# A change to a kernel

A Trainium2 kernel in Tile for eight cores. Each change is traced through the code before it is run; then its result is given, and at the end why.

## The inputs

From the reference program:

~~~python
kernel_name = 'mk_adaln_d1_jaxref_r8_c11021'
~~~

The reference program's inputs, by name, type and shape, before any split over the cores:

~~~text
L0_attn_hidden_states: bfloat16 [16, 256, 128]
L0_attn_Wq: bfloat16 [128, 128]
L0_attn_Wk: bfloat16 [128, 128]
L0_attn_Wv: bfloat16 [128, 128]
L0_attn_Wg: bfloat16 [128, 128]
L0_attn_Wo: bfloat16 [128, 128]
L0_attn_sk_w1: bfloat16 [128, 16]
L0_attn_sk_w2: bfloat16 [16, 256]
L0_attn_sk_b2: bfloat16 [256]
L0_attn_sv_w1: bfloat16 [128, 16]
L0_attn_sv_w2: bfloat16 [16, 256]
L0_attn_sv_b2: bfloat16 [256]
L0_attn_gnorm_w: bfloat16 [32]
L0_ffn_router_ln_w: bfloat16 [128]
L0_ffn_router_ln_b: bfloat16 [128]
L0_ffn_router_w: bfloat16 [128, 8]
L0_ffn_router_b: bfloat16 [8]
L0_ffn_exp_ln_w: bfloat16 [8, 128]
L0_ffn_exp_ln_b: bfloat16 [8, 128]
L0_ffn_w1: bfloat16 [8, 128, 512]
L0_ffn_b1: bfloat16 [8, 512]
L0_ffn_w2: bfloat16 [8, 512, 128]
L0_ffn_b2: bfloat16 [8, 128]
L0_ffn_out_ln_w: bfloat16 [128]
L0_ffn_out_ln_b: bfloat16 [128]
L0_c: bfloat16 [16, 128]
L0_wmod: bfloat16 [128, 768]
~~~

## The kernel

This version passes the check below. Parts that the changes do not touch are left out, as marked.

~~~python
import numpy as np
import ml_dtypes
import concourse.bass as bass
from concourse import mybir
BF = mybir.dt.bfloat16
F32 = mybir.dt.float32
ALU = mybir.AluOpType
AF = mybir.ActivationFunctionType
AX = mybir.AxisListType
ALL = ("core_a", "core_b", "hbm")
GROUPS = [list(range(8))]
EPS = 1e-5
# ... lines 13 to 32 left out
def kernel(tc, ins, outs):
    nc = tc.nc
    with nc.allow_low_precision(reason="bf16 matmul operands"):
        _body(tc, nc, {k.replace("L0_", ""): v[(slice(None),) * len(v.shape)] for k, v in ins.items()}, outs[0][:, :, :])
def _body(tc, nc, I, out):
    V, S, G, T, SP = nc.vector, nc.scalar, nc.gpsimd, nc.tensor, nc.sync
    consts = nc.inline_tensor(_tables(), name="tabs")
    from contextlib import ExitStack
    with ExitStack() as es:
        W = es.enter_context(tc.tile_pool(name="w", bufs=1))
        P = es.enter_context(tc.tile_pool(name="p", bufs=2))
# ... lines 44 to 46 left out
        def ps_h(name, dt=F32, n=512):
            return PS.tile([128, n], dt, name=name, tag="h", bufs=2)
        def ps_m(name, dt=F32, n=512):
            return PS.tile([128, n], dt, name=name, tag="a1", bufs=3)
        def ps_b(b, name, dt=F32, n=512):
            return PS.tile([128, n], dt, name=name, tag="a%d" % b, bufs=3)
        S.preload_act_table_set("natural_log_exp_and_others")
# ... lines 54 to 59 left out
        trig, tri, ident, ones = tab[:, 0:512], tab[:, 512:640], tab[:, 640:768], tab[:, 768:896]
        wmod = W.tile([128, 768], BF, name="wmod")
        lw1 = W.tile([128, 32], BF, name="lw1")
        lw2 = W.tile([32, 512], BF, name="lw2")
        b2bc = W.tile([128, 512], BF, name="b2bc")
        wts = {n: W.tile([128, 128], BF, name=n) for n in ("Wq", "Wk", "Wo")}
        vgw = W.tile([128, 256], BF, name="vgw")
        w1raw = W.tile([128, 512], BF, name="w1raw")
        b1row = W.tile([1, 512], BF, name="b1row")
        wr = W.tile([128, 8], BF, name="wr")
        brow = W.tile([1, 8], BF, name="brow")
        b2e = W.tile([8, 128], BF, name="b2e")
# ... lines 72 to 74 left out
        x2 = W.tile([128, 4, 128], BF, name="x2")
        warm = W.tile([128, 512], BF, name="warm")
        V.memset(warm[:].bitcast(F32), 0.0)
        V.memset(lw2[:], 0.0)
        SP.dma_start(x[:], xsrc.rearrange("b (j p) d -> p (b j) d", p=128))
        S.dma_start(Rc[:], I["c"])
        S.dma_start(tab[:, 512:896], consts[:, 512:896])
        SP.dma_start(wmod[:], I["wmod"])
        SP.dma_start(wts["Wk"][:], I["attn_Wk"])
        S.dma_start(wts["Wq"][:], I["attn_Wq"])
        SP.dma_start(lw1[:, 0:16], I["attn_sk_w1"])
        SP.dma_start(lw1[:, 16:32], I["attn_sv_w1"])
        S.dma_start(tab[:, 0:512], consts[:, 0:512])
        SP.dma_start(lw2[0:16, 0:256], I["attn_sk_w2"])
        SP.dma_start(lw2[16:32, 256:512], I["attn_sv_w2"])
        SP.dma_start(b2bc[:, 0:256], I["attn_sk_b2"].unsqueeze(0).broadcast_to([128, 256]))
        SP.dma_start(b2bc[:, 256:512], I["attn_sv_b2"].unsqueeze(0).broadcast_to([128, 256]))
        SP.dma_start(vgw[:, 0:128], I["attn_Wv"])
        SP.dma_start(vgw[:, 128:256], I["attn_Wg"])
        G.dma_start(Re[0:1, :], I["ffn_exp_ln_w"])
        G.dma_start(Re[1:2, :], I["ffn_exp_ln_b"])
        G.dma_start(w1raw[:], I["ffn_w1"][0])
        G.dma_start(b1row[:], I["ffn_b1"])
        G.dma_start(R[0:1, :].rearrange("a (r i) -> a r i", r=4), I["attn_gnorm_w"].unsqueeze(0).unsqueeze(0).broadcast_to([1, 4, 32]))
        G.dma_start(R[1:2, :], I["ffn_router_ln_w"].unsqueeze(0))
        G.dma_start(R[2:3, :], I["ffn_router_ln_b"].unsqueeze(0))
        SP.dma_start(wr[:], I["ffn_router_w"])
        SP.dma_start(brow[:], I["ffn_router_b"].unsqueeze(0))
        SP.dma_start(wts["Wo"][:], I["attn_Wo"])
        SP.dma_start(x2[:].rearrange("p (b j) d -> p b (j d)", b=2), xsrc.rearrange("b (p j) d -> p b (j d)", p=128))
        SP.dma_start(olnw[:], I["ffn_out_ln_w"].unsqueeze(0).broadcast_to([128, 128]))
        SP.dma_start(olnb[:], I["ffn_out_ln_b"].unsqueeze(0).broadcast_to([128, 128]))
        SP.dma_start(b2e[:], I["ffn_b2"])
        w2src = I["ffn_w2"].rearrange("e (p c) h -> p e (c h)", c=4)
        w2v = w2[:].rearrange("p e c h -> p e (c h)")
        SP.dma_start(w2v[:, 0:4, :], w2src[:, 0:4, :])
        SP.dma_start(w2v[:, 4:8, :], w2src[:, 4:8, :])
        epsc = W.tile([128, 1], F32, name="epsc")
        V.memset(epsc[:], EPS)
        onec = W.tile([128, 1], F32, name="onec")
        V.memset(onec[:], 1.0)
        mhalf = W.tile([128, 8], F32, name="mhalf")
        V.memset(mhalf[:], -0.5)
        o128 = W.tile([128, 128], BF, name="o128")
        V.memset(o128[:], 1.0 / 128)
        kz = W.tile([128, 2, 4, 256], BF, name="kz")
        V.memset(kz[:].bitcast(F32), 0.0)
        wvz = W.tile([128, 4, 512], BF, name="wvz")
        V.memset(wvz[:].bitcast(F32), 0.0)
        def warmup(n):
# ... lines 125 to 136 stand in the diff
            return S.activation(dst, l[:], AF.Exp, scale=-0.5)
        def rsqrt_pool(dst, var, nm, n):
            l = P.tile([128, n], F32, name="ve_" + nm)
            V.tensor_scalar(l[:], var, EPS, None, ALU.add)
            G.tensor_tensor(dst, l[:], mhalf[:, 0:n], ALU.pow)
        warmup(8)
        st1 = W.tile([128, 4, 6], F32, name="st1")
        mv1 = W.tile([128, 4, 2], F32, name="mv1")
        for j in range(4):
            V.bn_stats(st1[:, j, :], x[:, j, :])
        for j in range(4):
            V.bn_aggr(mv1[:, j, :], st1[:, j, :])
        colp = ps_h("colp")
        T.matmul(colp[:, 0:2], Rc[:], ident[0:2, 0:2], start=True, stop=True)
# ... lines 151 to 153 left out
        rsqrt_act(rs1[:], mv1[:, :, 1], "rs1", 4)
        ec = W.tile([128, 2], F32, name="ec")
        S.activation(ec[:], ccol[:], AF.Exp, scale=-1.0)
        V.tensor_scalar(ec[:], ec[:], 1.0, None, ALU.add)
        rc = W.tile([128, 2], F32, name="rc")
        V.reciprocal(rc[:], ec[:])
        sc = W.tile([128, 2], BF, name="sc")
        V.tensor_tensor(sc[:], ccol[:], rc[:], ALU.mult)
        xh = W.tile([128, 4, 128], BF, name="xh")
        for j in range(4):
            V.tensor_scalar(xh[:, j, :], x[:, j, :], mv1[:, j, 0:1], rs1[:, j : j + 1], ALU.subtract, ALU.mult)
        modp = ps_h("modp")
        for m in range(2):
            T.matmul(modp[:, 2 * m : 2 * m + 2], wmod[:, 128 * m : 128 * m + 128], sc[:], start=True, stop=True)
# ... lines 168 to 170 left out
        V.tensor_scalar(ca[:], modp[:, 2:4], 1.0, None, ALU.add)
        hT = W.tile([128, 512], BF, name="hT")
        for b in range(2):
            xT = ps_b(b, "xT", BF)
            for j in range(2):
                T.transpose(xT[:, 128 * j : 128 * j + 128], xh[:, 2 * b + j, :], ident)
            hs = hT[:, 256 * b : 256 * b + 256]
            if b == 0:
                S.activation(hs, xT[:, 0:256], AF.Identity, bias=sa[:, b : b + 1], scale=ca[:, b : b + 1])
            else:
                V.tensor_scalar(hs, xT[:, 0:256], ca[:, b : b + 1], sa[:, b : b + 1], ALU.mult, ALU.add)
        sw = {}
        for n in ("Wk", "Wq"):
            sw[n] = W.tile([128, 128], BF, name=n + "s")
            d = sw[n][:].rearrange("p (h u i) -> p h u i", h=4, u=2)
            s_ = wts[n][:].rearrange("p (h u i) -> p h u i", h=4, u=2)
            G.tensor_copy(d[:, :, 0, :], s_[:, :, 1, :])
            G.tensor_copy(d[:, :, 1, :], s_[:, :, 0, :])
        w1Tp = ps_h("w1Tp", BF)
        T.transpose(w1Tp[0:32, 0:128], lw1[:], ident)
        w1T = W.tile([32, 128], BF, name="w1T")
        V.tensor_copy(w1T[:], w1Tp[0:32, 0:128])
        wskvp = ps_h("wskvp")
        T.matmul(wskvp[:], w1T[:], lw2[:], start=True, stop=True)
        wskv = W.tile([128, 512], BF, name="wskv")
        S.copy(wskv[:], wskvp[:])
# ... lines 197 to 229 stand in the diff
        w1a = W.tile([128, 8, 512], BF, name="w1a")
        modb = W.tile([128, 2, 4, 128], F32, name="modb")
        gg = W.tile([128, 2, 2, 128], F32, name="gg")
        wob = W.tile([128, 2, 128], BF, name="wob")
        oA = W.tile([128, 2, 128], F32, name="oA")
        oB = W.tile([128, 2, 128], F32, name="oB")
        xB = W.tile([128, 4, 128], F32, name="xB")
# ... lines 237 to 291 stand in the diff
            lo = P.tile([128, 2, 128], F32, name="glo" + nm)
            G.tensor_scalar(lo[:], src, -0.25, None, ALU.min)
            ge = P.tile([128, 2, 128], F32, name="gge" + nm)
            G.tensor_scalar(ge[:], src, 0.0, None, ALU.is_ge)
# ... lines 296 to 319 stand in the diff
                G.tensor_tensor(oA[:, b, :], olnw[:], gg[:, b, 1, :], ALU.mult)
# ... lines 321 to 335 stand in the diff
            V.tensor_copy(rb[:], rbp[:, 0:8])
            V.tensor_tensor(rb[:], rb[:], rbp[:, 8:16], ALU.add)
        x1 = W.tile([128, 4, 128], F32, name="x1")
        xhT = W.tile([128, 4, 128], BF, name="xhT")
        wgt = W.tile([128, 4, 8], F32, name="wgt")
        acc = W.tile([128, 4, 128], F32, name="acc")
# ... lines 342 to 560 stand in the diff
        for b in range(2):
            j0 = 2 * b
            xs = slice(j0, j0 + 2)
            rhs = xhT[:, xs, :]
            has = {}
            def first(e):
                ha = has[e] = P.tile([128, 4, 256], BF, name="ha", bufs=6)
                for cp in range(2):
                    hp = ps_b(1 if (b == 1 and e % 2 and e > 2) else 0, "hp")
                    for c in range(2):
                        T.matmul(hp[:, 256 * c : 256 * c + 256], w1a[:, e, 128 * (2 * cp + c) : 128 * (2 * cp + c) + 128], rhs, start=True, stop=True)
                    gelu_set(S.activation(ha[:, 2 * cp : 2 * cp + 2, :], hp[:].rearrange("p (c t) -> p c t", c=2), AF.Gelu))
            def second(e):
                ep = ps_h("ep")
# ... lines 575 to 577 left out
                for j in range(2):
                    V.scalar_tensor_tensor(acc[:, j0 + j, :], ep[:, 128 * j : 128 * j + 128], wgt[:, j0 + j, e : e + 1], acc[:, j0 + j, :], ALU.mult, ALU.add)
            first(0)
            for e in range(8):
                if e < 7:
                    first(e + 1)
# ... lines 584 to 586 left out
            for j in range(2):
                V.bn_stats(st4[:, j, :], acc[:, j0 + j, :])
                V.bn_aggr(mv4[:, j, :], st4[:, j, :])
            ve = P.tile([128, 2], F32, name="ve")
            V.tensor_scalar(ve[:], mv4[:, :, 1], EPS, None, ALU.add)
            rs4 = P.tile([128, 2], F32, name="rs4")
            G.tensor_tensor(rs4[:], ve[:], mhalf[:, 0:2], ALU.pow)
            f1 = P.tile([128, 2, 128], F32, name="f1")
            for j in range(2):
                V.scalar_tensor_tensor(f1[:, j, :], acc[:, j0 + j, :], mv4[:, j, 0:1], oA[:, b, :], ALU.subtract, ALU.mult)
                V.scalar_tensor_tensor(fin[:, j0 + j, :], f1[:, j, :], rs4[:, j : j + 1], xB[:, j0 + j, :], ALU.mult, ALU.add)
        with tc.collective(replica_groups=GROUPS, shared_outs=[every[:]], sems=2) as cc:
            for b in range(2):
                xs = slice(2 * b, 2 * b + 2)
                inc = cc.remote_dma_broadcast_einops(
                    every[:, :, xs, :].rearrange("p r j d -> p r (j d)"),
                    fin[:, xs, :].rearrange("p j d -> p (j d)"),
                    remote_sem=cc.sems[b],
                    repeat="R p f -> S p R f",
                )
                cc.wait_inc(cc.sems[b], inc, acquire=[every[:, :, xs, :]])
# ... lines 608 to 610 left out
~~~

## The check

Each version is built for the chip and then run in the instruction-level simulator with its race detector on. The run must end, and the outputs must be finite and agree with the reference within bounds. A version can fail by a data race, a semaphore race, a deadlock, NaN or inf, wrong values, a read of memory that it has not written, or a refusal by the build. The simulator fills memory that was never written with NaN and refuses most reads of bytes that still belong to an earlier tile. Tile gives a tile its slot at its first write; tiles of one tag take their slots in the order in which the code first writes them, while other ready work may be reordered; a deadlock over slots is found when the kernel is built. The race detector takes semaphore waits and drains, with what follows from them, as order. Queue order serves between TensorE's matmuls and transposes, except in the row-tile case below; on another engine it does not order a compute instruction's write after an earlier compute instruction's read, whatever the distance. It also counts as data races, when nothing orders them, two engines on one PSUM bank and 32-partition quadrant, reads included; two matmuls from different row tiles of one tiling mode into one bank and quadrant; and two Pool instructions in which different Q7 cores both read or both write the same 16 partitions, the cores being counted from each operand's start partition. A wait on an engine's compute instruction covers its earlier compute instructions. Most reads of SBUF or PSUM bytes last written under another tensor's name are refused, padding included.

## Change 1, to the kernel above

~~~diff
--- before.py
+++ after.py
@@ -125,12 +125,6 @@
             wp_ = ps_h("warm")
             for _ in range(n):
                 T.matmul(wp_[:], warm[:, 0:128], warm[:], start=True, stop=True)
-        def keepwarm(n, after):
-            wp_ = ps_h("warm")
-            for i_ in range(n):
-                m_ = T.matmul(wp_[:], warm[:, 0:128], warm[:], start=True, stop=True)
-                if i_ == 0:
-                    tc.add_manual_dep(m_.ins, after.ins.name, mybir.DependencyInfo(mybir.DependencyClass.Sync, mybir.DependencyReason.DATA), reason="clock")
         def rsqrt_act(dst, var, nm, n):
             l = P.tile([128, n], F32, name="ln_" + nm)
             S.activation(l[:], var, AF.Ln, bias=epsc[:])
@@ -197,33 +191,7 @@
         qr = W.tile([128, 2, 256], BF, name="qr")
         wkv = W.tile([128, 4, 512], BF, name="wkv")
         E32P, E32N = float(np.exp(32.0)), float(np.exp(-32.0))
-        def rope(b):
-            hs = hT[:, 256 * b : 256 * b + 256]
-            pr = {}
-            for n in ("Wk", "Wq"):
-                pp = ps_b(b, n + "p")
-                T.matmul(pp[:, 0:256], wts[n][:], hs, start=True, stop=True)
-                T.matmul(pp[:, 256:512], sw[n][:], hs, start=True, stop=True)
-                kk = P.tile([128, 2, 256], BF, name=n + "r")
-                V.tensor_tensor(kk[:], pp[:].rearrange("p (u t) -> p u t", u=2), trig.rearrange("p (u t) -> p u t", u=2), ALU.mult)
-                pr[n] = kk
-            kk = pr["Wk"]
-            for h in range(4):
-                r = slice(32 * h, 32 * h + 32)
-                V.tensor_tensor(kz[r, b, h, :], kk[r, 0, :], kk[r, 1, :], ALU.add)
-            V.tensor_tensor(qr[:, b, :], pr["Wq"][:, 0, :], pr["Wq"][:, 1, :], ALU.add)
-        def slots(b):
-            for j in (2 * b, 2 * b + 1):
-                sp = ps_h("sp")
-                T.matmul(sp[:], hT[:, 128 * j : 128 * j + 128], wskv[:], start=True, stop=False)
-                T.matmul(sp[:], o128[:], b2bc[:], start=False, stop=True)
-                wr_ = P.tile([128, 512], BF, name="wkvr")
-                S.activation(wr_[:], sp[:], AF.Exp)
-                V.tensor_scalar(wkv[:, j, :], wr_[:], E32P, E32N, ALU.min, ALU.max)
-        rope(0)
-        slots(0)
         exps = []
-        lastb0 = []
         col = W.tile([128, 7], F32, name="col")
         vv = W.tile([128, 4, 128], BF, name="vv")
         sg = W.tile([128, 4, 128], BF, name="sg")
@@ -237,55 +205,47 @@
         wrs = W.tile([128, 8], F32, name="wrs")
         rb = W.tile([128, 8], F32, name="rb")
         identf = W.tile([128, 128], F32, name="identf")
-        def bg_columns():
+        def columns():
             colp2 = ps_h("colp2")
             T.matmul(colp2[:, 0:3], R[:], ident[0:3, 0:3], start=True, stop=True)
             for ch in range(2):
                 T.matmul(colp2[:, 5 + ch : 6 + ch], b2bc[:, 256 + 128 * ch : 384 + 128 * ch], o128[:, 0:1], start=True, stop=True)
             V.tensor_copy(col[:, 0:3], colp2[:, 0:3])
             V.tensor_copy(col[:, 5:7], colp2[:, 5:7])
-        def bg_wv():
-            for ch in range(2):
-                sp = ps_h("svT")
-                T.matmul(sp[:], wskv[:, 256 + 128 * ch : 384 + 128 * ch], hT[:], start=True, stop=True)
-                wr_ = P.tile([128, 512], BF, name="wvr")
-                S.activation(wr_[:], sp[:], AF.Exp, bias=col[:, 5 + ch : 6 + ch])
-                for u in range(2):
-                    r = slice(64 * u, 64 * u + 64)
-                    V.tensor_scalar(wvz[r, 2 * ch + u, :], wr_[r, :], E32P, E32N, ALU.min, ALU.max)
-        def bg_w1():
+            V.tensor_scalar(won[:], wts["Wo"][:], col[:, 0:1], None, ALU.mult)
+        wvr = {}
+        def svT(ch):
+            sp = ps_h("svT")
+            T.matmul(sp[:], wskv[:, 256 + 128 * ch : 384 + 128 * ch], hT[:], start=True, stop=True)
+            wvr[ch] = P.tile([128, 512], BF, name="wvr")
+            S.activation(wvr[ch][:], sp[:], AF.Exp, bias=col[:, 5 + ch : 6 + ch])
+        def wvclip(ch):
+            for u in range(2):
+                r = slice(64 * u, 64 * u + 64)
+                V.tensor_scalar(wvz[r, 2 * ch + u, :], wvr[ch][r, :], E32P, E32N, ALU.min, ALU.max)
+        Me = W.tile([128, 128], BF, name="Me")
+        dg = W.tile([128, 128], BF, name="dg")
+        upt = {}
+        def w1col():
             cep = ps_h("cep")
             T.matmul(cep[:, 0:2], Re[:], ident[0:2, 0:2], start=True, stop=True)
             ce = W.tile([128, 2], F32, name="ce")
             V.tensor_copy(ce[:], cep[:, 0:2])
             drow = W.tile([128, 1], F32, name="drow")
             V.tensor_tensor(drow[:], ce[:, 1:2], ce[:, 0:1], ALU.subtract)
-            Me = W.tile([128, 128], BF, name="Me")
+            V.tensor_scalar(dg[:], ident, ce[:, 0:1], None, ALU.mult)
             V.tensor_scalar(Me[:], ones, drow[:], 1.0 / 128, ALU.mult, ALU.mult)
-            dg = W.tile([128, 128], BF, name="dg")
-            V.tensor_scalar(dg[:], ident, ce[:, 0:1], None, ALU.mult)
-            up = ps_h("up")
+        def w1up():
+            up = upt[0] = ps_h("up")
             T.matmul(up[:], dg[:], w1raw[:], start=True, stop=False)
             T.matmul(up[:], Me[:], w1raw[:], start=False, stop=False)
             T.matmul(up[:], o128[0:1, :], b1row[:], start=False, stop=True)
+        def w1send():
             w1own = W.tile([128, 512], BF, name="w1own")
-            S.copy(w1own[:].rearrange("p (c i) -> p i c", c=4), up[:].rearrange("p (i c) -> p i c", c=4))
+            S.copy(w1own[:].rearrange("p (c i) -> p i c", c=4), upt[0][:].rearrange("p (i c) -> p i c", c=4))
             with tc.collective(replica_groups=GROUPS, shared_outs=[w1a[:]], sems=1) as cc:
                 inc = cc.remote_dma_broadcast_einops(w1a[:], w1own[:], remote_sem=cc.sems[0], repeat="R p f -> S p R f")
                 cc.wait_inc(cc.sems[0], inc, acquire=[w1a[:]])
-        def bg_vg(b):
-            vg = ps_h("vg")
-            for j in range(2):
-                T.matmul(vg[:, 256 * j : 256 * j + 256], hT[:, 256 * b + 128 * j : 256 * b + 128 * j + 128], vgw[:], start=True, stop=True)
-            vgv = vg[:].rearrange("p (j u d) -> p j u d", j=2, u=2)
-            S.copy(vv[:, 2 * b : 2 * b + 2, :], vgv[:, :, 0, :])
-            e1 = P.tile([128, 2, 128], F32, name="e1")
-            S.activation(e1[:], vgv[:, :, 1, :], AF.Exp, scale=-1.0)
-            e2 = P.tile([128, 2, 128], F32, name="e2")
-            S.activation(e2[:], e1[:], AF.Ln, bias=onec[:])
-            e3 = P.tile([128, 2, 128], F32, name="e3")
-            exps.append(S.activation(e3[:], e2[:], AF.Exp, scale=-1.0))
-            V.tensor_tensor(sg[:, 2 * b : 2 * b + 2, :], e3[:], vgv[:, :, 1, :], ALU.mult)
         def gate(dst, src, nm):
             hi = P.tile([128, 2, 128], F32, name="ghi" + nm)
             G.tensor_scalar(hi[:], src, 0.25, None, ALU.max)
@@ -296,24 +256,21 @@
             G.tensor_tensor(hi[:], hi[:], lo[:], ALU.subtract)
             G.tensor_tensor(hi[:], hi[:], ge[:], ALU.mult)
             G.tensor_tensor(dst, hi[:], lo[:], ALU.add)
-        scb = W.tile([128, 2, 128], BF, name="scb")
-        def bg_ga():
+        won = W.tile([128, 128], BF, name="won")
+        def mpa():
             mp = ps_h("mpa")
             for b in range(2):
-                V.tensor_scalar(scb[:, b, :], ones, sc[:, b : b + 1], None, ALU.mult)
                 T.matmul(mp[:, 128 * b : 128 * b + 128], scb[:, b, :], wmod[:, 256:384], start=True, stop=True)
             S.copy(modb[:, :, 0, :], mp[:, 0:256].rearrange("p (b d) -> p b d", b=2))
             gate(gg[:, :, 0, :], modb[:, :, 0, :], "a")
-            won = W.tile([128, 128], BF, name="won")
-            V.tensor_scalar(won[:], wts["Wo"][:], col[:, 0:1], None, ALU.mult)
+        def wobs():
             for b in range(2):
                 G.tensor_tensor(wob[:, b, :], won[:], gg[:, b, 0, :], ALU.mult)
-        def bg_mod():
-            for b in range(2):
-                mp = ps_h("mp")
-                T.matmul(mp[:, 0:384], scb[:, b, :], wmod[:, 384:768], start=True, stop=True)
-                S.copy(modb[:, b, 1:4, :], mp[:, 0:384].rearrange("p (k d) -> p k d", k=3))
-                G.tensor_scalar(modb[:, b, 2, :], modb[:, b, 2, :], 1.0, None, ALU.add)
+        def mods(b):
+            mp = ps_h("mp")
+            T.matmul(mp[:, 0:384], scb[:, b, :], wmod[:, 384:768], start=True, stop=True)
+            S.copy(modb[:, b, 1:4, :], mp[:, 0:384].rearrange("p (k d) -> p k d", k=3))
+            G.tensor_scalar(modb[:, b, 2, :], modb[:, b, 2, :], 1.0, None, ALU.add)
         def bg_gb():
             gate(gg[:, :, 1, :], modb[:, :, 3, :], "b")
             for b in range(2):
@@ -321,15 +278,16 @@
                 G.tensor_tensor(oB[:, b, :], olnb[:], gg[:, b, 1, :], ALU.mult)
             for j in range(4):
                 G.tensor_tensor(xB[:, j, :], x1[:, j, :], oB[:, j // 2, :], ALU.add)
-        def bg_router():
+        Mr = W.tile([128, 128], F32, name="Mr")
+        wrf = W.tile([128, 8], F32, name="wrf")
+        def rprep():
             V.tensor_copy(identf[:], ident)
             V.tensor_scalar(wrs[:], wr[:], col[:, 1:2], None, ALU.mult)
             drc = W.tile([128, 1], F32, name="drc")
             V.tensor_tensor(drc[:], col[:, 2:3], col[:, 1:2], ALU.subtract)
-            Mr = W.tile([128, 128], F32, name="Mr")
+            V.tensor_copy(wrf[:], wr[:])
             V.tensor_scalar(Mr[:], ones, drc[:], None, ALU.mult)
-            wrf = W.tile([128, 8], F32, name="wrf")
-            V.tensor_copy(wrf[:], wr[:])
+        def rbias():
             rbp = ps_h("rbp")
             T.matmul(rbp[:, 0:8], Mr[:], wrf[:], start=True, stop=True)
             T.matmul(rbp[:, 8:16], ones[0:1, :], brow[:], start=True, stop=True)
@@ -342,219 +300,320 @@
         triB = tri.unsqueeze(1).broadcast_to([128, 4, 128])
         def v4(t):
             return t[:].rearrange("p (h t) -> p h t", h=4)
+        scb = W.tile([128, 2, 128], BF, name="scb")
         def causal(t_):
             G.affine_select(out=t_[:], in_=t_[:], compare_op=ALU.is_ge, fill=0.0, base=0, pattern=[[0, 4], [1, 128]], channel_multiplier=-1)
         def gelu_set(op_):
             for d_ in exps:
                 tc.add_manual_dep(op_.ins, d_.ins.name, mybir.DependencyInfo(mybir.DependencyClass.NoSync, mybir.DependencyReason.DATA), reason="one table switch")
-        def ps_r(b, name, dt=F32):
-            return ps_b(1, name, dt)
         def attention(b):
-            j0 = 2 * b
-            c0 = 256 * b
-            if b == 1:
-                rope(1)
-                yield
-                slots(1)
-                yield
-            sT = []
-            for nm, so, to in (("d0", 0, 0), ("od", 0, 128), ("d1", 128, 128)):
-                sp = ps_b(b, "sT" + nm)
+            j0, c0 = 2 * b, 256 * b
+            xs = slice(j0, j0 + 2)
+            hs = hT[:, c0 : c0 + 256]
+            f, t = {}, {}
+            def stage(fn):
+                f[fn.__name__] = fn
+                return fn
+            def proj(n):
+                t[n] = pp = ps_b(b, n + "p")
+                T.matmul(pp[:, 0:256], wts[n][:], hs, start=True, stop=True)
+                T.matmul(pp[:, 256:512], sw[n][:], hs, start=True, stop=True)
+            def rope(n):
+                t[n + "r"] = kk = P.tile([128, 2, 256], BF, name=n + "r")
+                V.tensor_tensor(kk[:], t[n][:].rearrange("p (u t) -> p u t", u=2), trig.rearrange("p (u t) -> p u t", u=2), ALU.mult)
+            f["projk"], f["projq"] = (lambda: proj("Wk")), (lambda: proj("Wq"))
+            f["ropek"], f["ropeq"] = (lambda: rope("Wk")), (lambda: rope("Wq"))
+            @stage
+            def kzs():
+                kk, qq = t["Wkr"], t["Wqr"]
                 for h in range(4):
-                    T.matmul(sp[:, 128 * h : 128 * h + 128], kz[:, b, h, so : so + 128], qr[:, b, to : to + 128], start=True, stop=True)
-                sb_ = P.tile([128, 4, 128], BF, name="sT_" + nm)
-                if nm == "od":
-                    S.copy(sb_[:], v4(sp))
-                elif nm == "d1":
-                    S.copy(sb_[:], v4(sp))
-                    causal(sb_)
+                    r = slice(32 * h, 32 * h + 32)
+                    V.tensor_tensor(kz[r, b, h, :], kk[r, 0, :], kk[r, 1, :], ALU.add)
+                V.tensor_tensor(qr[:, b, :], qq[:, 0, :], qq[:, 1, :], ALU.add)
+            def slot(u):
+                j = j0 + u
+                sp = ps_h("sp")
+                T.matmul(sp[:], hT[:, 128 * j : 128 * j + 128], wskv[:], start=True, stop=False)
+                T.matmul(sp[:], o128[:], b2bc[:], start=False, stop=True)
+                t["w%d" % u] = P.tile([128, 512], BF, name="wkvr")
+                S.activation(t["w%d" % u][:], sp[:], AF.Exp)
+            def clip(u):
+                V.tensor_scalar(wkv[:, j0 + u, :], t["w%d" % u][:], E32P, E32N, ALU.min, ALU.max)
+            for u in range(2):
+                f["sp%d" % u], f["clip%d" % u] = (lambda u=u: slot(u)), (lambda u=u: clip(u))
+            @stage
+            def vg():
+                t["vg"] = vg_ = ps_b(1, "vg")
+                for j in range(2):
+                    T.matmul(vg_[:, 256 * j : 256 * j + 256], hT[:, c0 + 128 * j : c0 + 128 * j + 128], vgw[:], start=True, stop=True)
+            def vgv(u):
+                return t["vg"][:].rearrange("p (j u d) -> p j u d", j=2, u=2)[:, :, u, :]
+            @stage
+            def silu1():
+                S.copy(vv[:, xs, :], vgv(0))
+                t["e1"] = P.tile([128, 2, 128], F32, name="e1")
+                S.activation(t["e1"][:], vgv(1), AF.Exp, scale=-1.0)
+            @stage
+            def silu2():
+                t["e2"] = P.tile([128, 2, 128], F32, name="e2")
+                S.activation(t["e2"][:], t["e1"][:], AF.Ln, bias=onec[:])
+            @stage
+            def silu3():
+                t["e3"] = P.tile([128, 2, 128], F32, name="e3")
+                exps.append(S.activation(t["e3"][:], t["e2"][:], AF.Exp, scale=-1.0))
+            @stage
+            def silu4():
+                V.tensor_tensor(sg[:, xs, :], t["e3"][:], vgv(1), ALU.mult)
+            BLK = ((0, 0), (0, 128), (128, 128))
+            def block(kind, i):
+                so, to = BLK[i]
+                t[kind + str(i)] = sp = ps_b(b, "%s%d" % (kind, i))
+                for h in range(4):
+                    if kind == "sT":
+                        T.matmul(sp[:, 128 * h : 128 * h + 128], kz[:, b, h, so : so + 128], qr[:, b, to : to + 128], start=True, stop=True)
+                    else:
+                        T.matmul(sp[:, 128 * h : 128 * h + 128], wvz[:, h, c0 + so : c0 + so + 128], t["pzT"][:, h // 2, to : to + 128], start=True, stop=True)
+            def masked(kind, i):
+                sb_ = t[kind + "b%d" % i] = P.tile([128, 4, 128], BF, name="%sb%d" % (kind, i))
+                if i == 1 or (i == 2 and b == 1):
+                    S.copy(sb_[:], v4(t[kind + str(i)]))
+                    if i == 2:
+                        causal(sb_)
                 else:
-                    V.tensor_tensor(sb_[:], v4(sp), triB, ALU.mult)
-                sT.append(sb_)
-            yield
-            def recip_cumsum(u, dt):
-                zp = ps_b(b, "zp")
+                    V.tensor_tensor(sb_[:], v4(t[kind + str(i)]), triB, ALU.mult)
+            for i in range(3):
+                f["sT%d" % i], f["m%d" % i] = (lambda i=i: block("sT", i)), (lambda i=i: masked("sT", i))
+                f["aT%d" % i], f["n%d" % i] = (lambda i=i: block("aT", i)), (lambda i=i: masked("aT", i))
+            def cum(u):
+                zp = t["zp%d" % u] = ps_h("zp")
                 k0, k1 = wkv[:, j0, 256 * u : 256 * u + 256], wkv[:, j0 + 1, 256 * u : 256 * u + 256]
                 T.matmul(zp[:, 0:256], tri, k0, start=True, stop=True)
                 T.matmul(zp[:, 256:512], ones, k0, start=True, stop=False)
                 T.matmul(zp[:, 256:512], tri, k1, start=False, stop=True)
-                lz = P.tile([128, 2, 256], F32, name="lz%d" % u)
-                S.activation(lz[:], zp[:].rearrange("p (j m) -> p j m", j=2), AF.Ln)
-                rz = P.tile([128, 2, 256], dt, name="rz%d" % u)
-                exps.append(S.activation(rz[:], lz[:], AF.Exp, scale=-1.0))
-                return rz
-            rzk = recip_cumsum(0, F32)
-            yield
-            lp = ps_b(b, "lp")
-            for h in range(4):
-                T.matmul(lp[:, 64 * h : 64 * h + 64], sT[0][:, h, :], wkv[:, j0, 64 * h : 64 * h + 64], start=True, stop=True)
-            for h in range(4):
-                o_ = lp[:, 256 + 64 * h : 256 + 64 * h + 64]
-                T.matmul(o_, sT[1][:, h, :], wkv[:, j0, 64 * h : 64 * h + 64], start=True, stop=False)
-                T.matmul(o_, sT[2][:, h, :], wkv[:, j0 + 1, 64 * h : 64 * h + 64], start=False, stop=True)
-            lg = P.tile([128, 2, 256], F32, name="lg")
-            V.tensor_tensor(lg[:], lp[:].rearrange("p (j m) -> p j m", j=2), rzk[:], ALU.mult)
-            lgv = lg[:].rearrange("p j (h m) -> p (j h) m", h=4)
-            rzv = recip_cumsum(1, BF)
-            yield
-            mx = P.tile([128, 8], F32, name="mx")
-            V.tensor_reduce(mx[:], lgv, AX.X, ALU.max)
-            ls = P.tile([128, 8, 64], F32, name="ls")
-            V.tensor_tensor(ls[:], lgv, mx[:].unsqueeze(2).broadcast_to([128, 8, 64]), ALU.subtract)
-            pe = P.tile([128, 8, 64], BF, name="pe")
-            exps.append(S.activation(pe[:], ls[:], AF.Exp, scale=float(32.0**-0.5)))
-            yield
-            pz = P.tile([128, 2, 256], BF, name="pz")
-            V.tensor_tensor(pz[:], pe[:].rearrange("p (j h) m -> p j (h m)", j=2), rzv[:], ALU.mult)
-            yield
-            ptp = ps_b(b, "ptp", BF)
-            for ch in range(2):
-                for j in range(2):
-                    T.transpose(ptp[:, 256 * ch + 128 * j : 256 * ch + 128 * j + 128], pz[:, j, 128 * ch : 128 * ch + 128], ident)
-            pzT = P.tile([128, 2, 256], BF, name="pzT")
-            S.copy(pzT[:], ptp[:].rearrange("p (c t) -> p c t", c=2))
-            yield
-            aT = []
-            for nm, so, to in (("d0", 0, 0), ("od", 0, 128), ("d1", 128, 128)):
-                ap_ = ps_b(b, "aT" + nm)
+            def lnz(u):
+                t["lz%d" % u] = P.tile([128, 2, 256], F32, name="lz%d" % u)
+                S.activation(t["lz%d" % u][:], t["zp%d" % u][:].rearrange("p (j m) -> p j m", j=2), AF.Ln)
+            def rcz(u):
+                t["rz%d" % u] = P.tile([128, 2, 256], BF if u else F32, name="rz%d" % u)
+                exps.append(S.activation(t["rz%d" % u][:], t["lz%d" % u][:], AF.Exp, scale=-1.0))
+            for u in range(2):
+                f["cum%d" % u], f["lnz%d" % u], f["rcz%d" % u] = (lambda u=u: cum(u)), (lambda u=u: lnz(u)), (lambda u=u: rcz(u))
+            @stage
+            def lp():
+                t["lp"] = lp_ = ps_b(b, "lp")
                 for h in range(4):
-                    T.matmul(ap_[:, 128 * h : 128 * h + 128], wvz[:, h, c0 + so : c0 + so + 128], pzT[:, h // 2, to : to + 128], start=True, stop=True)
-                ab = P.tile([128, 4, 128], BF, name="aT_" + nm)
-                if nm == "od":
-                    S.copy(ab[:], v4(ap_))
-                elif nm == "d1":
-                    S.copy(ab[:], v4(ap_))
-                    causal(ab)
+                    T.matmul(lp_[:, 64 * h : 64 * h + 64], t["sTb0"][:, h, :], wkv[:, j0, 64 * h : 64 * h + 64], start=True, stop=True)
+                for h in range(4):
+                    o_ = lp_[:, 256 + 64 * h : 256 + 64 * h + 64]
+                    T.matmul(o_, t["sTb1"][:, h, :], wkv[:, j0, 64 * h : 64 * h + 64], start=True, stop=False)
+                    T.matmul(o_, t["sTb2"][:, h, :], wkv[:, j0 + 1, 64 * h : 64 * h + 64], start=False, stop=True)
+            @stage
+            def lg():
+                t["lg"] = P.tile([128, 2, 256], F32, name="lg")
+                V.tensor_tensor(t["lg"][:], t["lp"][:].rearrange("p (j m) -> p j m", j=2), t["rz0"][:], ALU.mult)
+            @stage
+            def mx():
+                t["lgv"] = t["lg"][:].rearrange("p j (h m) -> p (j h) m", h=4)
+                t["mx"] = P.tile([128, 8], F32, name="mx")
+                V.tensor_reduce(t["mx"][:], t["lgv"], AX.X, ALU.max)
+            @stage
+            def ls():
+                t["ls"] = P.tile([128, 8, 64], F32, name="ls")
+                V.tensor_tensor(t["ls"][:], t["lgv"], t["mx"][:].unsqueeze(2).broadcast_to([128, 8, 64]), ALU.subtract)
+            @stage
+            def pe():
+                t["pe"] = P.tile([128, 8, 64], BF, name="pe")
+                exps.append(S.activation(t["pe"][:], t["ls"][:], AF.Exp, scale=float(32.0**-0.5)))
+            @stage
+            def pz():
+                t["pz"] = P.tile([128, 2, 256], BF, name="pz")
+                V.tensor_tensor(t["pz"][:], t["pe"][:].rearrange("p (j h) m -> p j (h m)", j=2), t["rz1"][:], ALU.mult)
+            @stage
+            def sm():
+                sm_ = P.tile([128, 8], F32, name="sm")
+                V.tensor_reduce(sm_[:], t["pe"][:], AX.X, ALU.add)
+                t["es2"] = P.tile([128, 8], F32, name="es2")
+                V.scalar_tensor_tensor(t["es2"][:], sm_[:], EPS, sm_[:], ALU.mult, ALU.mult)
+            @stage
+            def ptp():
+                t["ptp"] = ptp_ = ps_b(b, "ptp", BF)
+                for ch in range(2):
+                    for j in range(2):
+                        T.transpose(ptp_[:, 256 * ch + 128 * j : 256 * ch + 128 * j + 128], t["pz"][:, j, 128 * ch : 128 * ch + 128], ident)
+            @stage
+            def pzT():
+                t["pzT"] = P.tile([128, 2, 256], BF, name="pzT")
+                S.copy(t["pzT"][:], t["ptp"][:].rearrange("p (c t) -> p c t", c=2))
+            @stage
+            def op():
+                t["op"] = op_ = ps_b(b, "op")
+                for h in range(4):
+                    T.matmul(op_[:, 32 * h : 32 * h + 32], t["aTb0"][:, h, :], vv[:, j0, 32 * h : 32 * h + 32], start=True, stop=True)
+                for h in range(4):
+                    o_ = op_[:, 128 + 32 * h : 160 + 32 * h]
+                    T.matmul(o_, t["aTb1"][:, h, :], vv[:, j0, 32 * h : 32 * h + 32], start=True, stop=False)
+                    T.matmul(o_, t["aTb2"][:, h, :], vv[:, j0 + 1, 32 * h : 32 * h + 32], start=False, stop=True)
+            @stage
+            def sq():
+                t["sq"] = P.tile([128, 256], F32, name="sq")
+                S.activation(t["sq"][:], t["op"][:, 0:256], AF.Square)
+            @stage
+            def ss():
+                ss_ = P.tile([128, 8], F32, name="ss")
+                V.tensor_reduce(ss_[:], t["sq"][:].rearrange("p (g d) -> p g d", g=8), AX.X, ALU.add)
+                t["sv"] = P.tile([128, 8], F32, name="sv_")
+                V.scalar_tensor_tensor(t["sv"][:], ss_[:], 1.0 / 32, t["es2"][:], ALU.mult, ALU.add)
+            @stage
+            def rso():
+                t["rso"] = P.tile([128, 8], F32, name="rso")
+                if b == 0:
+                    lnv = P.tile([128, 8], F32, name="lnv")
+                    S.activation(lnv[:], t["sv"][:], AF.Ln)
+                    exps.append(S.activation(t["rso"][:], lnv[:], AF.Exp, scale=-0.5))
                 else:
-                    V.tensor_tensor(ab[:], v4(ap_), triB, ALU.mult)
-                aT.append(ab)
-            yield
-            sm = P.tile([128, 8], F32, name="sm")
-            V.tensor_reduce(sm[:], pe[:], AX.X, ALU.add)
-            es2 = P.tile([128, 8], F32, name="es2")
-            V.scalar_tensor_tensor(es2[:], sm[:], EPS, sm[:], ALU.mult, ALU.mult)
-            op = ps_b(b, "op")
-            for h in range(4):
-                T.matmul(op[:, 32 * h : 32 * h + 32], aT[0][:, h, :], vv[:, j0, 32 * h : 32 * h + 32], start=True, stop=True)
-            for h in range(4):
-                o_ = op[:, 128 + 32 * h : 160 + 32 * h]
-                T.matmul(o_, aT[1][:, h, :], vv[:, j0, 32 * h : 32 * h + 32], start=True, stop=False)
-                T.matmul(o_, aT[2][:, h, :], vv[:, j0 + 1, 32 * h : 32 * h + 32], start=False, stop=True)
-            sq = P.tile([128, 256], F32, name="sq")
-            S.activation(sq[:], op[:, 0:256], AF.Square)
-            ss = P.tile([128, 8], F32, name="ss")
-            ssi = V.tensor_reduce(ss[:], sq[:].rearrange("p (g d) -> p g d", g=8), AX.X, ALU.add)
-            if b == 1:
-                tc.add_manual_dep(ssi.ins, lastb0[0].ins.name, mybir.DependencyInfo(mybir.DependencyClass.NoSync, mybir.DependencyReason.DATA), reason="first batch first")
-            sv_ = P.tile([128, 8], F32, name="sv_")
-            V.scalar_tensor_tensor(sv_[:], ss[:], 1.0 / 32, es2[:], ALU.mult, ALU.add)
-            rso = P.tile([128, 8], F32, name="rso")
-            if b == 0:
-                lnv = P.tile([128, 8], F32, name="lnv")
-                S.activation(lnv[:], sv_[:], AF.Ln)
-                exps.append(S.activation(rso[:], lnv[:], AF.Exp, scale=-0.5))
-            else:
-                G.tensor_tensor(rso[:], sv_[:], mhalf[:], ALU.pow)
-            yield
-            on = P.tile([128, 8, 32], BF, name="on")
-            V.tensor_tensor(on[:], op[:, 0:256].rearrange("p (g d) -> p g d", g=8), rso[:].unsqueeze(2).broadcast_to([128, 8, 32]), ALU.mult)
-            og = P.tile([128, 2, 128], BF, name="og")
-            V.tensor_tensor(og[:], on[:].rearrange("p (j h) d -> p j (h d)", j=2), sg[:, j0 : j0 + 2, :], ALU.mult)
-            yield
-            otp = ps_b(b, "otp", BF)
-            for j in range(2):
-                T.transpose(otp[:, 128 * j : 128 * j + 128], og[:, j, :], ident)
-            oT = P.tile([128, 256], BF, name="oT")
-            S.copy(oT[:], otp[:, 0:256])
-            yield
-            yp = ps_b(b, "yp")
-            for j in range(2):
-                T.matmul(yp[:, 128 * j : 128 * j + 128], oT[:].rearrange("p (t j) -> p j t", j=2)[:, j, :], wob[:, b, :], start=True, stop=True)
-            xs = slice(j0, j0 + 2)
-            x1i = V.tensor_tensor(x1[:, xs, :], yp[:, 0:256].rearrange("p (j d) -> p j d", j=2), x2[:, xs, :], ALU.add)
-            if b == 0:
-                keepwarm(6, x1i)
-            yield
-            st2 = P.tile([128, 2, 6], F32, name="st2")
-            mv2 = P.tile([128, 2, 2], F32, name="mv2")
-            for j in range(2):
-                V.bn_stats(st2[:, j, :], x1[:, j0 + j, :])
-                V.bn_aggr(mv2[:, j, :], st2[:, j, :])
-            rs2 = P.tile([128, 2], F32, name="rs2")
-            (rsqrt_act if b == 0 else rsqrt_pool)(rs2[:], mv2[:, :, 1], "rs2", 2)
-            yield
-            h2 = P.tile([128, 2, 128], F32, name="h2")
-            h3 = P.tile([128, 2, 128], F32, name="h3")
-            st3 = P.tile([128, 2, 6], F32, name="st3")
-            mv3 = P.tile([128, 2, 2], F32, name="mv3")
-            for j in range(2):
-                V.scalar_tensor_tensor(h2[:, j, :], x1[:, j0 + j, :], mv2[:, j, 0:1], modb[:, b, 2, :], ALU.subtract, ALU.mult)
-                h3i = V.scalar_tensor_tensor(h3[:, j, :], h2[:, j, :], rs2[:, j : j + 1], modb[:, b, 1, :], ALU.mult, ALU.add)
-                V.bn_stats(st3[:, j, :], h3[:, j, :])
-                V.bn_aggr(mv3[:, j, :], st3[:, j, :])
-            if b == 0:
-                keepwarm(6, h3i)
-            rs3 = P.tile([128, 2], F32, name="rs3")
-            re_ = (rsqrt_act if b == 0 else rsqrt_pool)(rs3[:], mv3[:, :, 1], "rs3", 2)
-            yield
-            if b == 0:
-                exps.append(re_)
-            nb = P.tile([128, 2], F32, name="nb")
-            V.tensor_tensor(nb[:], mv3[:, :, 0], rs3[:], ALU.mult)
-            V.tensor_scalar(nb[:], nb[:], -1.0, 1.0, ALU.mult, ALU.add)
-            x3 = P.tile([128, 2, 128], F32, name="x3")
-            x3p = ps_b(b, "x3p", F32, 512)
-            for j in range(2):
-                x3i = V.tensor_scalar(x3[:, j, :], h3[:, j, :], rs3[:, j : j + 1], nb[:, j : j + 1], ALU.mult, ALU.add)
-                T.transpose(x3p[:, 128 * j : 128 * j + 128], x3[:, j, :], identf[:])
-            S.copy(xhT[:, xs, :], x3p[:, 0:256].rearrange("p (j t) -> p j t", j=2))
-            yield
-            if b == 0:
-                lastb0.append(x3i)
-            xrT = P.tile([128, 2, 128], F32, name="xrT")
-            V.tensor_copy(xrT[:], x3p[:, 0:256].rearrange("p (j t) -> p j t", j=2))
-            rp = ps_r(b, "rp")
-            for j in range(2):
-                T.matmul(rp[:, 8 * j : 8 * j + 8], xrT[:, j, :], wrs[:], start=True, stop=True)
-            rl = P.tile([128, 2, 8], F32, name="rl")
-            V.tensor_tensor(rl[:], rp[:, 0:16].rearrange("p (j e) -> p j e", j=2), rb[:].unsqueeze(1).broadcast_to([128, 2, 8]), ALU.add)
-            yield
-            m8 = P.tile([128, 2, 8], F32, name="m8")
-            for j in range(2):
-                V.max(m8[:, j, :], rl[:, j, :])
-            dm = P.tile([128, 2, 1], F32, name="dm")
-            V.tensor_tensor(dm[:], m8[:, :, 0:1], m8[:, :, 1:2], ALU.subtract)
-            th = P.tile([128, 2, 1], F32, name="th")
-            gelu_set(S.activation(th[:], dm[:], AF.Tanh, scale=0.5))
-            yield
-            wlo = P.tile([128, 2], F32, name="wlo")
-            V.tensor_scalar(wlo[:], th[:, :, 0], -0.5, 0.5, ALU.mult, ALU.add)
-            whi = P.tile([128, 2, 8], F32, name="whi")
-            for j in range(2):
-                V.tensor_scalar(whi[:, j, :], rl[:, j, :], m8[:, j, 0:1], th[:, j, :], ALU.is_ge, ALU.mult)
-                V.tensor_scalar(wgt[:, j0 + j, :], rl[:, j, :], m8[:, j, 1:2], wlo[:, j : j + 1], ALU.is_ge, ALU.mult)
-            V.tensor_tensor(wgt[:, xs, :], wgt[:, xs, :], whi[:], ALU.add)
-            yield
-            wb = P.tile([128, 2, 8], BF, name="wb")
-            V.tensor_copy(wb[:], wgt[:, xs, :])
-            wtp = ps_r(b, "wtp", BF)
-            for j in range(2):
-                T.transpose(wtp[0:8, 128 * j : 128 * j + 128], wb[:, j, :], ident)
-            wT = P.tile([8, 256], BF, name="wT")
-            V.tensor_copy(wT[:], wtp[0:8, 0:256])
-            bp = ps_r(b, "bp")
-            for j in range(2):
-                T.matmul(bp[:, 128 * j : 128 * j + 128], wT[:, 128 * j : 128 * j + 128], b2e[:], start=True, stop=True)
-            V.tensor_copy(acc[:, xs, :], bp[:, 0:256].rearrange("p (j d) -> p j d", j=2))
-            yield
-        gens = [attention(0), attention(1)]
-        bg = {0: [bg_w1], 1: [bg_columns], 2: [bg_wv], 4: [bg_ga], 5: [lambda: bg_vg(0)], 7: [lambda: bg_vg(1)], 8: [bg_mod], 9: [bg_router]}
-        for step in range(64):
-            for f_ in bg.get(step, ()):
-                f_()
-            next(gens[0], None)
-            if step >= 6:
-                next(gens[1], None)
+                    G.tensor_tensor(t["rso"][:], t["sv"][:], mhalf[:], ALU.pow)
+            @stage
+            def on():
+                t["on"] = P.tile([128, 8, 32], BF, name="on")
+                V.tensor_tensor(t["on"][:], t["op"][:, 0:256].rearrange("p (g d) -> p g d", g=8), t["rso"][:].unsqueeze(2).broadcast_to([128, 8, 32]), ALU.mult)
+            @stage
+            def og():
+                t["og"] = P.tile([128, 2, 128], BF, name="og")
+                V.tensor_tensor(t["og"][:], t["on"][:].rearrange("p (j h) d -> p j (h d)", j=2), sg[:, xs, :], ALU.mult)
+            @stage
+            def otp():
+                t["otp"] = ps_b(b, "otp", BF)
+                for j in range(2):
+                    T.transpose(t["otp"][:, 128 * j : 128 * j + 128], t["og"][:, j, :], ident)
+            @stage
+            def oT():
+                t["oT"] = P.tile([128, 256], BF, name="oT")
+                S.copy(t["oT"][:], t["otp"][:, 0:256])
+            @stage
+            def yp():
+                t["yp"] = ps_b(b, "yp")
+                for j in range(2):
+                    T.matmul(t["yp"][:, 128 * j : 128 * j + 128], t["oT"][:].rearrange("p (t j) -> p j t", j=2)[:, j, :], wob[:, b, :], start=True, stop=True)
+            @stage
+            def x1s():
+                V.tensor_tensor(x1[:, xs, :], t["yp"][:, 0:256].rearrange("p (j d) -> p j d", j=2), x2[:, xs, :], ALU.add)
+            @stage
+            def bn2():
+                st2 = P.tile([128, 2, 6], F32, name="st2")
+                t["mv2"] = P.tile([128, 2, 2], F32, name="mv2")
+                for j in range(2):
+                    V.bn_stats(st2[:, j, :], x1[:, j0 + j, :])
+                for j in range(2):
+                    V.bn_aggr(t["mv2"][:, j, :], st2[:, j, :])
+            @stage
+            def rs2():
+                t["rs2"] = P.tile([128, 2], F32, name="rs2")
+                (rsqrt_act if b == 0 else rsqrt_pool)(t["rs2"][:], t["mv2"][:, :, 1], "rs2", 2)
+            @stage
+            def h2():
+                t["h2"] = P.tile([128, 2, 128], F32, name="h2")
+                for j in range(2):
+                    V.scalar_tensor_tensor(t["h2"][:, j, :], x1[:, j0 + j, :], t["mv2"][:, j, 0:1], modb[:, b, 2, :], ALU.subtract, ALU.mult)
+            @stage
+            def h3():
+                t["h3"] = P.tile([128, 2, 128], F32, name="h3")
+                for j in range(2):
+                    V.scalar_tensor_tensor(t["h3"][:, j, :], t["h2"][:, j, :], t["rs2"][:, j : j + 1], modb[:, b, 1, :], ALU.mult, ALU.add)
+            @stage
+            def bn3():
+                st3 = P.tile([128, 2, 6], F32, name="st3")
+                t["mv3"] = P.tile([128, 2, 2], F32, name="mv3")
+                for j in range(2):
+                    V.bn_stats(st3[:, j, :], t["h3"][:, j, :])
+                for j in range(2):
+                    V.bn_aggr(t["mv3"][:, j, :], st3[:, j, :])
+            @stage
+            def rs3():
+                t["rs3"] = P.tile([128, 2], F32, name="rs3")
+                r_ = (rsqrt_act if b == 0 else rsqrt_pool)(t["rs3"][:], t["mv3"][:, :, 1], "rs3", 2)
+                if b == 0:
+                    exps.append(r_)
+            @stage
+            def x3():
+                nb = P.tile([128, 2], F32, name="nb")
+                V.tensor_tensor(nb[:], t["mv3"][:, :, 0], t["rs3"][:], ALU.mult)
+                V.tensor_scalar(nb[:], nb[:], -1.0, 1.0, ALU.mult, ALU.add)
+                x3_ = P.tile([128, 2, 128], F32, name="x3")
+                t["x3p"] = ps_b(b, "x3p", F32, 512)
+                for j in range(2):
+                    V.tensor_scalar(x3_[:, j, :], t["h3"][:, j, :], t["rs3"][:, j : j + 1], nb[:, j : j + 1], ALU.mult, ALU.add)
+                    T.transpose(t["x3p"][:, 128 * j : 128 * j + 128], x3_[:, j, :], identf[:])
+            @stage
+            def xhTs():
+                S.copy(xhT[:, xs, :], t["x3p"][:, 0:256].rearrange("p (j t) -> p j t", j=2))
+            @stage
+            def router1():
+                xrT = P.tile([128, 2, 128], F32, name="xrT")
+                V.tensor_copy(xrT[:], t["x3p"][:, 0:256].rearrange("p (j t) -> p j t", j=2))
+                rp = ps_b(1, "rp")
+                for j in range(2):
+                    T.matmul(rp[:, 8 * j : 8 * j + 8], xrT[:, j, :], wrs[:], start=True, stop=True)
+                t["rl"] = P.tile([128, 2, 8], F32, name="rl")
+                V.tensor_tensor(t["rl"][:], rp[:, 0:16].rearrange("p (j e) -> p j e", j=2), rb[:].unsqueeze(1).broadcast_to([128, 2, 8]), ALU.add)
+            @stage
+            def router2():
+                t["m8"] = m8 = P.tile([128, 2, 8], F32, name="m8")
+                for j in range(2):
+                    V.max(m8[:, j, :], t["rl"][:, j, :])
+                dm = P.tile([128, 2, 1], F32, name="dm")
+                V.tensor_tensor(dm[:], m8[:, :, 0:1], m8[:, :, 1:2], ALU.subtract)
+                t["th"] = P.tile([128, 2, 1], F32, name="th")
+                gelu_set(S.activation(t["th"][:], dm[:], AF.Tanh, scale=0.5))
+            @stage
+            def router3():
+                wlo = P.tile([128, 2], F32, name="wlo")
+                V.tensor_scalar(wlo[:], t["th"][:, :, 0], -0.5, 0.5, ALU.mult, ALU.add)
+                whi = P.tile([128, 2, 8], F32, name="whi")
+                for j in range(2):
+                    V.tensor_scalar(whi[:, j, :], t["rl"][:, j, :], t["m8"][:, j, 0:1], t["th"][:, j, :], ALU.is_ge, ALU.mult)
+                    V.tensor_scalar(wgt[:, j0 + j, :], t["rl"][:, j, :], t["m8"][:, j, 1:2], wlo[:, j : j + 1], ALU.is_ge, ALU.mult)
+                V.tensor_tensor(wgt[:, xs, :], wgt[:, xs, :], whi[:], ALU.add)
+            @stage
+            def bias2():
+                wb = P.tile([128, 2, 8], BF, name="wb")
+                V.tensor_copy(wb[:], wgt[:, xs, :])
+                wtp = ps_b(1, "wtp", BF)
+                for j in range(2):
+                    T.transpose(wtp[0:8, 128 * j : 128 * j + 128], wb[:, j, :], ident)
+                wT = P.tile([8, 256], BF, name="wT")
+                V.tensor_copy(wT[:], wtp[0:8, 0:256])
+                bp = ps_b(1, "bp")
+                for j in range(2):
+                    T.matmul(bp[:, 128 * j : 128 * j + 128], wT[:, 128 * j : 128 * j + 128], b2e[:], start=True, stop=True)
+                V.tensor_copy(acc[:, xs, :], bp[:, 0:256].rearrange("p (j d) -> p j d", j=2))
+            return f
+        A, B = attention(0), attention(1)
+        def run(seq):
+            for n in seq.split():
+                if n[0] == "+":
+                    eval(n[1:], {}, calls)
+                else:
+                    (A if n[0] == "0" else B)[n[1:]]()
+        def keepwarm(n):
+            wp_ = ps_h("warm")
+            for _ in range(n):
+                T.matmul(wp_[:], warm[:, 0:128], warm[:], start=True, stop=True)
+        calls = dict(columns=columns, svT=svT, wvclip=wvclip, w1col=w1col, w1up=w1up, w1send=w1send, mpa=mpa, wobs=wobs, mods=mods, rprep=rprep, rbias=rbias, keepwarm=keepwarm)
+        V.tensor_scalar(scb[:, 0, :], ones, sc[:, 0:1], None, ALU.mult)
+        V.tensor_scalar(scb[:, 1, :], ones, sc[:, 1:2], None, ALU.mult)
+        ET = mybir.EngineType
+        with tc.manual_schedule(engines={ET.PE, ET.Activation, ET.DVE}):
+            run(
+                "0projk 0projq +mpa() 0ropek 0sp0 0sp1 0ropeq 1projk 0vg 0silu1 1projq 0kzs 0clip0 0clip1 0silu2 0silu3 0sT0 0m0 0sT1 0m1"
+                " 0cum0 0sT2 0m2 0lnz0 0rcz0 +w1col() +columns() 1ropek 0lp +w1up() 0lg +svT(0) 0mx +svT(1) 0cum1 0ls 0lnz1 0rcz1 +wvclip(0) +wvclip(1)"
+                " 0pe 0pz 1sp0 1sp1 1ropeq 0ptp 0pzT 0sm 0aT0 0n0 0aT1 0n1 0aT2 0n2 +w1send() 1kzs 0op 0sq 1sT0 1sT1"
+                " 1sT2 0ss 0rso 1clip0 1clip1 0silu4 1m1 +wobs() 0on 0og 0otp 1m0 0oT 0yp 1cum0 1m2 1lnz0 +mods(0) +rprep() 0x1s"
+                " 1lp 1rcz0 +keepwarm(4) 0bn2 0rs2 0h2 0h3 +rbias() 0bn3 1vg 1silu1 0rs3 1lg 1silu2 1silu3 1cum1 1lnz1 1rcz1 0x3 0xhTs"
+                " 1mx 1ls 1pe"
+            )
+        for n in "0router1 0router2 0router3 0bias2 1pz 1ptp 1pzT 1aT0 1aT1 1aT2 1n0 1n1 1n2 1sm 1op 1sq 1ss 1rso 1silu4 1on 1og 1otp 1oT 1yp 1x1s 1bn2 1rs2 1h2 1h3 1bn3 1rs3 1x3 1xhTs 1router1 1router2 1router3 1bias2".split():
+            (A if n[0] == "0" else B)[n[1:]]()
+        run("+mods(1)")
         bg_gb()
         fin = W.tile([128, 4, 128], BF, name="fin")
         every = W.tile([128, 8, 4, 128], BF, name="every")
~~~

### Trace

**Step 1. Hunks in order.**
- `keepwarm(n, after)` is removed, along with its Sync dependency; a later `keepwarm(n)` has none.
- The global `rope`, `slots` and their `rope(0)`, `slots(0)` calls go, as does `lastb0`. They touch `kz`, `qr`, `wkv`, and tags h, a0, a1.
- The `bg_*` functions become `columns`, `svT`, `wvclip`, `w1col`, `w1up`, `w1send`, `mpa`, `wobs`, `mods(b)`, `rprep`, `rbias`. They touch `col`, `wvz`, `w1own`, `w1a`, `modb`, `gg`, `wob`, `rb`, and tag h.
- `bg_vg` becomes stages `vg`, `silu1` to `silu4`; its PSUM tile moves from h to a1.
- `attention(b)` becomes a dictionary of stages, with state in `t`.
- A first string runs under `tc.manual_schedule` for PE, Activation and DVE. A second list, then `run("+mods(1)")` and `bg_gb()`, run outside it.

**Step 2. Names and early values.** `scb` is written by two `V.tensor_scalar` lines before the manual block, and `mpa` and `mods` read it after. `won` is allocated at `won = W.tile(...)` and written in `columns()`; `+columns()` stands long before `+wobs()`. `wvr[ch]` is set in `svT` before `wvclip`. `upt[0]` is set by `+w1up()` before `+w1send()`. `0ropek` follows `0projk`, and `0kzs` follows `0ropeq`. Strings join with leading spaces, so `1sT1` and `1sT2` stay two words. Each name resolves.

**Step 3. Tag h, two slots.** Before the block come `warm`, `colp`, `modp`, `w1Tp` and `wskvp`. Inside: `mpa`, `sp`, `sp`, `zp`, `cep`, `colp2`, `up`, `svT`, `svT`, `zp`, `sp`, `sp`, and so on. Question: does `up`, written at `+w1up()` and read only at `+w1send()`, block the tiles between? It holds one slot. `svT(1)` needs the other, freed by the Exp of `svT(0)`, which is earlier on ScalarE. `0cum1` then needs the Exp of `svT(1)`, also earlier than `0lnz1`. `1sp0` follows `0lnz1`, and `1sp1` needs the Exp of `1sp0`. One free slot is enough for each, since slots come from a free pool; no reader of these waits behind the copy in `w1send`.

**Step 4. Tag a1, three slots.** First `xT`, then B's `Wkp`, A's `vg`, and B's `Wqp`. `Wqp` takes a slot once `xT` has been read by `V.tensor_scalar(hs, ...)`. `vg` lives until `0silu4`. At `1sT0`, B's two projections have been read by `1ropek` and `1ropeq`, leaving two slots: `1sT0`, `1sT1`. `1sT2` needs a third. Does PE wait on something that waits on PE? `0silu4` on VectorE follows `0ss`, `1clip0`, `1clip1`; `0ss` needs `0sq`, which needs `0op`, issued by PE before `1sT0`. `1m1` on ScalarE needs only `1sT1` and `0rso`. So a slot comes free without any PE instruction after `1sT2`: a stall, not a cycle.

**Step 5. Tag a0, three slots.** Before the block comes `xT`; in the first string: `Wkp`, `Wqp`, `sT0`, `sT1`, `sT2`, `lp`, `ptp`, `aT0`, `aT1`, `aT2`, `op`, `otp`, `yp`, `x3p`. The first three need only the reader of `xT`, `S.activation(hs, ...)`; each later one takes a slot whose reader (`ropek`, `ropeq`, `m0`, `m1`, `m2`, `lg`, `pzT`, `n0`, `n1`, `n2`, `on`) stands earlier in its own queue. No cycle shows.

**Step 6. Tag reuse in pool P.** With `bufs=2`, most names occur once per batch. `wkvr` occurs four times: `0clip0` and `0clip1` come before `1sp0`. `wvr` occurs twice. These fit.

**Step 7. Table ordering.** `gelu_set` adds edges from each entry in `exps` at that moment. At `0router2` the list holds A's entries and B's `silu3`, `rcz0`, `rcz1`, `pe`. All were traced in the first string and none reads the Tanh. B's `rso`, `rs2` and `rs3` use `ALU.pow` on GpSimd, so no later Exp is left out.

**Step 8. `modb`, region by region.** The tile is `[128, 2, 4, 128]` in the `bufs=1` pool.
- `mpa` writes `modb[:, :, 0, :]`: both batches, row 0.
- `mods(b)` writes `modb[:, b, 1:4, :]` and then adds 1.0 to `modb[:, b, 2, :]`.
- `h2` reads `modb[:, b, 2, :]`; `h3` reads `modb[:, b, 1, :]`; `bg_gb` reads `modb[:, :, 3, :]`.

For b = 0, `+mods(0)` stands before `0x1s`, and `0h2`, `0h3` come later: written first. For b = 1, is there a `mods(1)` before `1h2`? The first string contains only `+mods(0)`. The second list reads `... 1x1s 1bn2 1rs2 1h2 1h3 1bn3 ... 1bias2` and contains no `mods`. The only other call is `run("+mods(1)")`, on the line after that loop. The removed `bg_mod` ran `for b in range(2)` at step 8, ahead of both batches' readers.

So `1h2` is traced with `modb[:, 1, 2, :]` as an operand that nothing has written. Tile takes dependencies from the order of the code, so the later `S.copy(modb[:, b, 1:4, :], ...)` becomes a write that waits for the earlier reads. Reordering cannot put it first. On every schedule, `V.scalar_tensor_tensor(t["h2"][:, j, :], ..., modb[:, b, 2, :], ...)` for b = 1 reads 128 never-written fp32 values per partition, and `1h3` does the same with row 1.

**Step 9. Consequence.** The region holds the simulator's NaN fill, since `modb` has a slot of its own and rows 1 to 3 of batch 1 have no earlier writer. If the read itself were let through, NaN would enter `h2`, `h3`, `mv3`, `x3`, the router and `acc` for batch 1.

**Step 10. The remaining places.** `bg_gb` reads row 3 after `mods(1)`, so `gg` row 1 is in order. `xB` reads `x1` after `1x1s`. `keepwarm(4)` writes a tile that nobody reads and frees it after its matmuls. `rb` is written by `rbias` before `0router1`. `identf` is written in `rprep` before `0x3`. None of these fails.

**Step 11. Weighing.** No slot cycle is found, so the build should complete. The certain fault is the read of `modb[:, 1, 2, :]` by `1h2` ahead of `+mods(1)`. It is a read of unwritten memory, and any NaN follows from it. The forecast is failure by that read, with a NaN report as the nearest alternative label.

Verdict before the run: it reads memory that it has not written, or goes out of bounds (chance of passing: 3 in 100).

### Result

The version read memory that it had not written, or went out of bounds.

~~~text
concourse.bass_interp.WorkerFailure: Worker process crashed during simulation: 1 (exit code 1), 2 (exit code 1), 3 (exit code 1), 4 (exit code 1), 5 (exit code 1), 6 (exit code 1), 7 (exit code 1), 8 (exit code 1)
Worker 1 raised RuntimeError: Attempt to read data for sbuf tensor modb_247 (id: 57) accessed memory that's uninitialized
(The other workers' errors are in this exception's `raised`, and on stderr.)
~~~

## Trying a fix

Step 8 found this fault. The `modb_247` in the message is `modb`, whose rows 1 and 2 of batch 1 are read by `1h3` and `1h2` before `run("+mods(1)")`. A repair must trace `mods(1)` ahead of `1h2`; no other printed stage reads a tile before its writer.

~~~diff
--- before.py
+++ after.py
@@ -612,7 +612,7 @@
                 " 1mx 1ls 1pe"
             )
+        run("+mods(1)")
         for n in "0router1 0router2 0router3 0bias2 1pz 1ptp 1pzT 1aT0 1aT1 1aT2 1n0 1n1 1n2 1sm 1op 1sq 1ss 1rso 1silu4 1on 1og 1otp 1oT 1yp 1x1s 1bn2 1rs2 1h2 1h3 1bn3 1rs3 1x3 1xhTs 1router1 1router2 1router3 1bias2".split():
             (A if n[0] == "0" else B)[n[1:]]()
-        run("+mods(1)")
         bg_gb()
         fin = W.tile([128, 4, 128], BF, name="fin")
~~~

With `mods(1)` traced before the second list, `1h2` and `1h3` wait for the `S.copy` and the GpSimd add, and `bg_gb` still follows. The call stays outside the manual block. Its PSUM tile takes a slot of tag h after `zp` of `1cum1`, whose Ln needs nothing later, and no stage of the second list uses that tag, so no slot cycle arises. The remaining risk is a race or a wrong value hidden behind the early stop. Chance of passing: 87 in 100.

The patched version passed the check.

The pass confirms that tracing `mods(1)` before the second list removes the read, and that no slot cycle, race or wrong value lay behind it in the simulator; the patched version was not run on a chip. The patch cures the fault and keeps the whole stage schedule. It gives up only the late place of `mods(1)`. Ending the first string with `+mods(1)` would also put it first by the code, but no run tested that.

## Why change 1 failed

The deciding rule is that a reader must be traced after its writer, since Tile takes dependencies from the order of the code. It comes from the code and Tile's tracking; the refusal comes from the simulator. Before the change, `bg_mod` filled rows 1 to 3 of both batches in one call at loop step 8, and `attention(1)`, begun at loop step 6, first read them at loop step 20. A chip would be harmed too (not run): batch 1 would be scaled and shifted by whatever bytes SBUF held.

The trace in hindsight. Step 8 decided it, and it holds.

The slot count of step 3 holds when recounted: with `up` in one of the two slots, `svT(0)`, `svT(1)` and `zp` take turns in the other, so `0cum1` does wait for the Exp of `svT(1)`.

The patched version keeps the same strings, so its pass settles the slot doubts of steps 3 to 5 and shows that the table edges of step 7 close no cycle.

To carry over. When a kernel's work is split into named stages run from lists, look up for each per-batch call, such as `mods(0)` and `mods(1)`, whether it stands before that batch's first reader; Tile orders a later-traced write after the read.
